# A change to a kernel

A Trainium2 kernel in Tile. Each change is traced through the code before it is run; then its result is given, and at the end why.

## The inputs

From the reference program:

~~~python
kernel_name = 'mk_xattn_ffn_d1_seqx_r2_b9cb98'
~~~

The reference program's inputs, by name, type and shape:

~~~text
x: float32 [16, 512, 512]
ctx_1024: float32 [16, 120, 512]
L0_xattn_Wq: float32 [512, 512]
L0_xattn_Wk: float32 [512, 512]
L0_xattn_Wv: float32 [512, 512]
L0_xattn_Wo: float32 [512, 512]
L0_ffn_w_gate: float32 [1536, 512]
L0_ffn_w_up: float32 [1536, 512]
L0_ffn_w_down: float32 [512, 1536]
~~~

## The kernel

This version passes the check below. Parts that the changes do not touch are left out, as marked.

~~~python
import math
from contextlib import ExitStack
import concourse.bass as bass
import concourse.tile as tile
from concourse import bass_isa, mybir
from concourse.bass import ts
from concourse._compat import with_exitstack
F32 = mybir.dt.float32
F32R = mybir.dt.float32r
I32 = mybir.dt.int32
I16 = mybir.dt.int16
U16 = mybir.dt.uint16
# ... lines 13 to 15 left out
AX = mybir.AxisListType
PSUM = bass.MemoryType.PSUM
DRAM = bass.MemoryType.DRAM
P = 128
NH = 16
DK = 32
HG = 4
LN_EPS = 1e-5
QMAX16 = 32767.0
SCALE_MIN = 1e-12
WBLOCK = 32
U16_ONE = 65536.0
SPLIT = 4096.0
# ... lines 29 to 34 stand in the diff
OVER_ALL = QMAX16 + 32.0
@with_exitstack
def tile_xattn_ffn(
    ctx: ExitStack,
    tc: tile.TileContext,
    x: bass.AP,
    cx: bass.AP,
    wq: bass.AP,
# ... lines 43 to 51 left out
    out: bass.AP,
):
    nc = tc.nc
    B, S, D = x.shape
    SK = cx.shape[1]
    FF = w_gate.shape[0]
    ND = D // P
# ... lines 59 to 65 stand in the diff
    const = ctx.enter_context(tc.tile_pool(name="const", bufs=1))
    dram = ctx.enter_context(tc.tile_pool(name="dram", bufs=1, space=DRAM))
    ident = const.tile([P, P], F32, name="ident")
    ahead = ctx.enter_context(tc.tile_pool(name="ahead", bufs=2))
    mhalf = const.tile([P, NQ], F32, name="mhalf")
# ... lines 71 to 77 stand in the diff
    x1_d = [dram.tile([NQ, P, D], F32, name=f"x1_{b}") for b in range(B)]
    g_d = dram.tile([B, P, 2, NF, S // 2], F32, name="g_d")
    B_LAST = B - 3
    u_d, p_d = (dram.tile([B - 1, P, 2, NF, S // 2], F32, name=f"{n}_d") for n in "up")
    u_last, p_last = (dram.tile([P, 2, NF, S // 2], F32, name=f"{n}_last") for n in "up")
    def row_stats(pool, t, mv, nm):
        st = pool.tile([P, 6], F32, tag="ln_st", name=f"st_{nm}", bufs=4)
        nc.vector.bn_stats(st, t)
        nc.vector.bn_aggr(mv, st)
    def inverse_std(pool, var, rstd, nm):
        ve, r0, h = (
            pool.tile([P, NQ], F32, tag=f"ln_{k}", name=f"{k}_{nm}")[:, : var.shape[1]]
            for k in ("ve", "r0", "h")
        )
        nc.gpsimd.tensor_scalar(ve, var, LN_EPS, None, ALU.add)
# ... lines 93 to 95 left out
        nc.gpsimd.tensor_scalar(h, h, -0.5, 1.5, ALU.mult, ALU.add)
        nc.gpsimd.tensor_tensor(rstd, r0, h, ALU.mult)
    class WeightBlock:
        def __init__(self, pool, bank, w, o, keep, nm):
            self.pool, self.bank, self.w, self.o, self.keep = pool, bank, w, o, keep
            self.nm, self.tag, self.I = f"{nm}_{o}", nm, w.shape[1]
        def load(self):
            self.wt = self.pool.tile(
                [P, self.I], F32, tag=f"raw_{self.tag}", name=f"wt_{self.nm}", bufs=1
            )
            nc.sync.dma_start(self.wt, self.w[ts(self.o, P), :])
        def quantize(self):
# ... lines 108 to 111 left out
            nc.vector.tensor_reduce(s, wb, AX.X, ALU.max, apply_absolute_value=True)
# ... lines 113 to 115 left out
            q = pool.tile([P, I], I16, tag=f"q_{tag}", name=f"wq_{nm}", bufs=1)
            qb = q.rearrange("p (n k) -> p n k", k=WBLOCK)
            nc.vector.tensor_tensor(
                qb, wb, r.unsqueeze(2).to_broadcast([P, nb, WBLOCK]), ALU.mult
            )
            nc.vector.tensor_scalar(q, q, 7.0, -8.0, ALU.min, ALU.max)
            nc.vector.tensor_tensor(
                wb, qb, s.unsqueeze(2).to_broadcast([P, nb, WBLOCK]), ALU.mult
            )
        def turn(self, c):
            tp = self.bank(f"tp_{self.nm}_{c}")
            for i in range(4):
                nc.tensor.transpose(tp[:, ts(i, P)], self.wt[:, ts(4 * c + i, P)], ident)
            def rest():
                hf = self.wt[:, ts(c, 512)]
                hi = hf.bitcast(I32)
                lo, mix = (
                    self.pool.tile([P, 512], F32, tag=f"rot_{k}", name=f"w{k}_{self.nm}_{c}", bufs=2)
                    for k in "ta"
                )
                nc.vector.tensor_scalar(hi, tp.bitcast(I32), HI_BITS, None, ALU.bitwise_and)
                nc.vector.tensor_tensor(lo, tp, hf, ALU.subtract)
                nc.scalar.mul(lo, lo, SPLIT)
                nc.gpsimd.tensor_tensor(mix, lo, hf, ALU.subtract)
                for k, t in enumerate((mix, lo, hf)):
                    self.keep(c, k, t)
            return rest
    with ExitStack() as at:
        p1 = at.enter_context(tc.tile_pool(name="at_1", bufs=2))
        wpool = at.enter_context(tc.tile_pool(name="at_w", bufs=1))
        p2 = at.enter_context(tc.tile_pool(name="at_2", bufs=2))
        at.enter_context(tc.manual_schedule(engines={ENG.PE, ENG.DVE, ENG.Activation}))
        ps_w = at.enter_context(tc.tile_pool(name="ps_w", bufs=3, space=PSUM))
        ps_st = at.enter_context(tc.tile_pool(name="ps_st", bufs=2, space=PSUM))
        ps_sm = at.enter_context(tc.tile_pool(name="ps_sm", bufs=1, space=PSUM))
        def load_weight(w, nm, pool):
            t = pool.tile([P, ND, D], F32, name=nm, bufs=1)
            nc.sync.dma_start(t, w.rearrange("(c p) e -> p c e", p=P))
# ... lines 154 to 165 stand in the diff
        def rotate(dst, ps, cos, sin, nm):
            n = ps.shape[1]
            v = (lambda y: y.rearrange("p (b k) -> p b k", k=SK)) if len(cos.shape) == 3 else (
                lambda y: y)
            t = p2.tile([P, S], F32, tag="rot_t", name=f"rt_{nm}")[:, :n]
            nc.vector.stream_shuffle(t, ps, pairs)
            a = p2.tile([P, S], F32, tag="rot_a", name=f"ra_{nm}")[:, :n]
            nc.vector.tensor_tensor(v(a), v(ps), cos, ALU.mult)
            nc.gpsimd.tensor_tensor(v(t), v(t), sin, ALU.mult)
            nc.gpsimd.tensor_tensor(dst, v(a), v(t), ALU.add)
        class Keys:
            def __init__(self, c):
                self.c = c
                self.cT = p1.tile([P, ND, SKC], F32, tag="cT", name=f"cT_{c}", bufs=1)
                self.vt = p1.tile([SK, BC, D], F32, tag="vt", name=f"vt_{c}")
                self.kT = p1.tile([P, NG, BC, P], F32, tag="kT", name=f"kT_{c}")
                if c == 0:
# ... lines 183 to 230 stand in the diff
                    inverse_std(p2, self.mv[:, :, 1], self.rstd, f"a_{self.b}")
            def normalize(self, q, engine=nc.gpsimd):
                xn = p2.tile([P, D], F32, tag="xn", name=f"xn_{self.b}_{q}", bufs=3)
                engine.tensor_scalar(
                    xn, self.xt[:, q, :], self.mv[:, q, 0:1], self.rstd[:, q : q + 1],
                    ALU.subtract, ALU.mult,
# ... lines 237 to 254 stand in the diff
                self.ao = p2.tile([P, NG, S], F32, tag="ao", name=f"ao_{self.b}")
                self.sm = ps_sm.tile([P, S], F32, tag="sm", name=f"sm_{self.b}")
                self.e = {}
            def scores(self, g, kT):
                b, qT = self.b, self.qs[g]
                self.st = [
                    ps_st.tile([P, 2, S], F32, tag="st", name=f"st_{b}_{g}_{i}") for i in range(2)
                ]
                for h in range(HG):
                    nc.tensor.matmul(
                        self.st[h // 2][:, h % 2, :], lhsT=kT[ts(h, DK), g, b % BC, :],
                        rhs=qT[ts(h, DK), :], start=True, stop=True, skip_group_check=True,
                    )
                self.mt = mts[(b * NG + g) % 2]
                for i in range(2):
                    nc.vector.tensor_reduce(
                        self.mt[:, 2 * i : 2 * i + 2, 0, :],
                        self.st[i].rearrange("p h (c j) -> p h c j", j=DK),
                        AX.X, ALU.max, apply_transpose=True,
                    )
                nc.vector.tensor_copy(self.mt[:, :, 1, :], self.mt[:, :, 0, :])
            def maxima(self, g):
                nm = f"{self.b}_{g}"
                tp = bank(f"tm_{nm}")[:, :P]
                nc.tensor.transpose(tp, self.mt.rearrange("p h k c -> p (h k c)"), ident)
                mx = p2.tile([P, DK], F32, tag="mx", name=f"mx_{nm}")
                nc.vector.tensor_reduce(
                    mx, tp.rearrange("p (a i) -> p i a", i=DK), AX.X, ALU.max
                )
                hl = p2.tile([P, DK], F32R, tag="mh", name=f"mh_{nm}")
                nc.vector.tensor_copy(hl, mx)
                lower_half(hl, mx, low_m)
                t = p2.tile([P, NB, DK], F32R, tag="nm", name=f"nm_{nm}", bufs=1)
                nc.vector.tensor_tensor(
                    t, hl.bitcast(F32).unsqueeze(1).to_broadcast([P, NB, DK]),
                    nrow.unsqueeze(2).to_broadcast([P, NB, DK]), ALU.mult,
                )
                self.nm = t.rearrange("p c i -> p (c i)")
            def exponentials(self, g):
                for h in range(HG):
                    nc.tensor.matmul(
                        self.st[h // 2][:, h % 2, :], lhsT=ones[ts(h, DK), :],
                        rhs=self.nm[ts(h, DK), :],
                        start=False, stop=True, skip_group_check=True,
                    )
                self.e[g] = []
                for i in range(2):
                    e = p2.tile([SK, 2, S], F32, tag="e", name=f"e_{self.b}_{g}_{i}", bufs=4)
                    nc.scalar.activation(e, self.st[i][:SK], AF.Exp)
                    self.e[g].append(e)
            def values(self, g, vt):
                b, e = self.b, self.e.pop(g)
                pv = bank(f"pv_{b}_{g}")
                for h in range(HG):
                    nc.tensor.matmul(
                        pv[ts(h, DK), :], lhsT=vt[:, b % BC, ts(g * HG + h, DK)],
                        rhs=e[h // 2][:, h % 2, :], start=True, stop=True,
                    )
                for h in range(HG):
                    nc.tensor.matmul(
                        self.sm[ts(h, DK), :], lhsT=sel[:SK, g, :], rhs=e[h // 2][:, h % 2, :],
                        start=(g == 0), stop=(g == NG - 1), skip_group_check=True,
                    )
                nc.scalar.copy(self.ao[:, g, :], pv)
            def reciprocals(self, part=slice(0, S)):
                if part.start == 0:
                    self.rc = p2.tile([P, S], F32, tag="rc", name=f"rc_{self.b}", bufs=1)
                    self.rh = p2.tile([P, S], F32R, tag="raw_wg", name=f"rh_{self.b}", bufs=1)
                nc.vector.reciprocal(self.rc[:, part], self.sm[:, part])
                nc.scalar.copy(self.rh[:, part], self.rc[:, part])
            def lower_reciprocals(self, part=slice(0, S)):
                lower_half(self.rh[:, part], self.rc[:, part], low_r)
            def divide(self, g, part=slice(0, S)):
                n = part.stop - part.start
                ps = bank(f"rp_{self.b}_{g}_{part.start}")[:, :n]
                nc.tensor.matmul(
                    ps, lhsT=rep[:, g, :], rhs=self.rh[:, part], start=True, stop=True
# ... lines 332 to 349 stand in the diff
            def end(self):
# ... lines 351 to 370 stand in the diff
        wk_sb = load_weight(wk, "wk_sb", p1)
        cos_q = p1.tile([P, S], F32, name="cos_q", bufs=1)
# ... lines 373 to 379 stand in the diff
            eye := bank("eye")[:, :P], lhsT=swap, rhs=swap, start=True, stop=True
        )
        nc.scalar.copy(ident, eye)
        sign = wpool.tile([P, 1], F32, name="sign")
        nc.vector.tensor_reduce(sign, swap, AX.X, ALU.add, negate=True)
        pairs = [i ^ 1 for i in range(32)]
        ones = wpool.tile([P, P], F32R, name="ones")
        nc.vector.tensor_scalar(ones, swap, 0.0, 1.0, ALU.mult, ALU.add)
        row = wpool.tile([P, DK], F32, name="row")
        nc.vector.tensor_reduce(
            row, ident.rearrange("p (h r) -> p r h", r=DK), AX.X, ALU.add
        )
        nrow = wpool.tile([P, NB], F32, name="nrow")
        nc.vector.tensor_tensor(nrow, row[:, :NB], row[:, NB:], ALU.add)
        nc.vector.tensor_scalar(nrow, nrow, -1.0, None, ALU.mult)
        low_m = wpool.tile([P, 1], F32, name="low_m")
        nc.vector.tensor_reduce(low_m, row[:, NB:], AX.X, ALU.add, negate=True)
        low_r = wpool.tile([P, 1], F32, name="low_r")
        nc.vector.tensor_reduce(
            low_r, row.rearrange("p (a k r) -> p k a r", k=2, r=NG)[:, 1], AX.XY, ALU.add,
            negate=True,
        )
        def lower_half(hl, t, low):
            nc.vector.scalar_tensor_tensor(
                out=hl, in0=hl.bitcast(F32), scalar=low, in1=t, op0=ALU.mult, op1=ALU.add
            )
        sel = wpool.tile([P, NG, DK], F32, name="sel")
        nc.vector.memset(sel, 0.0)
        for g in range(NG):
            nc.vector.memset(sel[:, g, :].rearrange("p (a k) -> p a k", k=NG)[:, :, g], 1.0)
        two_rows = wpool.tile([P, HG, NG], F32, name="two_rows")
        by_head = ident.rearrange("p (h r) -> p h r", r=DK)
        nc.vector.tensor_tensor(two_rows, by_head[:, :, :NG], by_head[:, :, NG : 2 * NG], ALU.add)
        rep = wpool.tile([P, NG, P], F32R, name="rep")
        for h in range(HG):
            for g in range(NG):
                nc.vector.tensor_copy(
                    rep[:, g, ts(h, DK)],
                    two_rows[:, h, g : g + 1].to_broadcast([P, DK]),
                )
        mts = [wpool.tile([P, HG, 2, NB], F32, name=f"mt{i}") for i in range(2)]
        cos_k = p1.tile([P, SK], F32, name="cos_k", bufs=1)
        sin_k = p1.tile([P, SK], F32, name="sin_k", bufs=1)
# ... lines 423 to 430 stand in the diff
            )
        first = [ahead.tile([P, 2, D], F32, tag="a", name=f"first_{i}") for i in range(2)]
        def first_tokens(q):
            t = first[q // 2][:, q % 2, :]
            nc.sync.dma_start(t, x1_d[0][q])
# ... lines 436 to 483 stand in the diff
                elif old:
                    old.values(NG - 1, keys[(b - 1) // BC].vt)
                here.exponentials(g)
                if weight and g == 2:
# ... lines 488 to 499 stand in the diff
                    for q in range(3):
                        new.normalize(q)
# ... lines 502 to 540 stand in the diff
        last.lower_reciprocals(halves[0])
        for g in range(NG):
            last.divide(g, halves[0])
# ... lines 544 to 565 stand in the diff
                idle, lhsT=ones, rhs=rep.rearrange("p g m -> p (g m)"), start=True, stop=True
            )
    H = S // 2
    N2 = NF // 2
    small = ctx.enter_context(tc.tile_pool(name="small", bufs=1, reuse_waits="tile"))
    ff = ctx.enter_context(tc.tile_pool(name="ff", bufs=1, reuse_waits="tile"))
    ps_tp = ctx.enter_context(tc.tile_pool(name="psf_tp", bufs=2, space=PSUM, reuse_waits="tile"))
    max_g = small.tile([P, NCH], F32, name="max_g")
    top_g = small.tile([P, NCH], F32, name="top_g")
    max_u = small.tile([P, NCH], F32, name="max_u")
    rows = small.tile([P, 2 * NCH], F32, name="rows")
    ones = small.tile([2, P], F32, name="ones")
# ... lines 578 to 588 stand in the diff
        nc.vector.tensor_reduce(m1, line[:n, :P], AX.X, ALU.max)
        m2 = small.tile([n, n], F32, name=f"diag_{nm}")
        nc.vector.tensor_scalar(m2, ident[:n, :n], m1, None, ALU.mult)
        every = bank(f"every_{nm}")
        nc.tensor.matmul(every[:, :n], lhsT=ones[:n, :], rhs=m2, start=True, stop=True)
        ma = small.tile([P, n], F32, name=f"most_{nm}")
        nc.vector.tensor_copy(ma, every[:, :n])
        return ma
    def scale_of(m, factor, nm):
        s = small.tile([P, 1], F32, name=f"scale_{nm}")
        nc.vector.tensor_scalar(s, m, factor, 1.0 / QMAX16, ALU.mult, ALU.mult)
        nc.vector.tensor_scalar(s, s, SCALE_MIN, None, ALU.max)
        r = small.tile([P, 1], F32, name=f"inv_{nm}")
        nc.vector.reciprocal(r, s)
        return s, r
    class Pieces:
        def __init__(self, pool, tag, shape, bufs, nm):
            self.mix, self.lo, self.hi = (
                pool.tile(shape, F32R, tag=f"{tag}{k}", name=f"{tag}{k}_{nm}", bufs=bufs)
                for k in ("m", "l", "h")
            )
        def all(self):
            return (self.mix, self.lo, self.hi)
    class Weights:
        def __init__(self, w_d, nm):
            self.w_d, self.nm, self.made = w_d, nm, {}
        def load(self, fs, ks=(0, 1, 2)):
            for f in fs:
                p = self.made.setdefault(f, {})
                for k in ks:
                    t = ff.tile([P, 512], F32R, tag=f"w{k}", name=f"{self.nm}_{f}_{k}", bufs=13)
                    nc.sync.dma_start(t.bitcast(F32), self.w_d[:, f, k, :])
                    p[k] = t
    def split_high(p, q, engine=nc.vector):
        engine.tensor_scalar(as_runs(p.hi, q), q, TO_256, TO_256, ALU.add, ALU.subtract)
    def split_low(p, q, mix=True):
        nc.vector.tensor_tensor(
            as_runs(p.lo, q), q, as_runs(p.hi, q).bitcast(F32), ALU.subtract
        )
        if mix:
            split_mix(p)
    def split_mix(p):
        nc.vector.scalar_tensor_tensor(
            out=p.mix, in0=p.lo.bitcast(F32), scalar=-SPLIT, in1=p.hi.bitcast(F32),
            op0=ALU.mult, op1=ALU.add,
# ... lines 634 to 636 left out
    def sums(ps, j, n, ks, lhs, rhs):
        for k in ks:
            for i in range(n):
                nc.tensor.matmul(
                    ps[:, j, :], lhsT=lhs(j, i)[k], rhs=rhs(j, i)[k],
                    start=(k == 0 and i == 0), stop=(k != 1 and i == n - 1),
                    skip_group_check=True,
# ... lines 644 to 657 left out
        for _ in range(n):
            nc.tensor.matmul(t[:, :P], lhsT=ident, rhs=ident, start=True, stop=True)
    with ExitStack() as gu:
        ps_mm = gu.enter_context(tc.tile_pool(name="psf_mm", bufs=3, space=PSUM, reuse_waits="tile"))
# ... lines 662 to 664 left out
        class Tokens:
# ... lines 666 to 672 left out
            def low(self, d, mix=True):
# ... lines 674 to 676 left out
            def short_mixes(self, pool, ds):
                if ds[0] == 0:
                    self.n = pool.tile([P, ND, S], I16, tag="xn", name=f"xn_{self.nm}", bufs=1)
                for d in ds:
                    nc.scalar.mul(self.n[:, d, :], self.p[d].mix.bitcast(F32), 1.0 / 256.0)
                if ds[-1] == ND - 1:
                    nc.sync.dma_start(xn_d[self.b], self.n)
            def fetch(self):
                self.room()
                nc.sync.dma_start(self.q, xq_d[self.b])
                self.n = xpool.tile([P, ND, S], I16, tag="xn", name=f"xn_{self.nm}", bufs=1)
                nc.sync.dma_start(self.n, xn_d[self.b])
            def mix(self, d):
                nc.scalar.mul(self.p[d].mix, self.n[:, d, :], 256.0)
        class Chunk:
            def __init__(self, w, x, b, f):
                self.w, self.x, self.b, self.f = w, x, b, f
                self.nm = f"{w.nm}_{b}_{f}"
            def begin(self):
                self.ps = ps_mm.tile([P, 2, S], F32, tag="mm", name=f"mm_{self.nm}")
                lhs = lambda j, d: self.w.made[2 * self.f + j][0][:, ts(d, P)]
                for d in range(ND):
                    for j in range(2):
                        nc.tensor.matmul(
                            self.ps[:, j, :], lhsT=lhs(j, d), rhs=self.x.p[d].mix,
                            start=(d == 0), stop=(d == ND - 1), skip_group_check=True,
                        )
            def divide(self):
                nc.scalar.mul(self.ps, self.ps, MIXED)
            def rest(self):
                for j in range(2):
                    sums(
                        self.ps, j, ND, (1, 2),
                        lambda j, d: {k: p[:, ts(d, P)] for k, p in self.w.made[2 * self.f + j].items()},
                        lambda j, d: self.x.p[d].all(),
                    )
            def out(self, dst):
                self.t = xpool.tile([P, 2, 2, H], F32, tag="t", name=f"t_{self.nm}", bufs=3)
                nc.scalar.copy(self.t, halves(self.ps))
                nc.sync.dma_start(part(dst, self.b, self.f), self.t)
            def largest(self, maxes, **how):
                i = self.b * N2 + self.f
                nc.vector.tensor_reduce(maxes[:, i : i + 1], self.t, AX.XYZ, ALU.max, **how)
# ... lines 720 to 724 left out
        xs = {0: Tokens(0, "g")}
        def load(b):
            xs[b] = Tokens(b, "g")
            xs[b].x1 = wp.tile([P, NQ, D], F32, tag="x1t", name=f"x1t_{b}", bufs=1)
            nc.sync.dma_start(xs[b].x1, x1_d[b].rearrange("q p d -> p q d"))
        wg.load(range(4), (0,))
# ... lines 731 to 737 stand in the diff
            nc.vector.tensor_scalar(
                xs[0].q[:, 2 * i : 2 * i + 2], t.rearrange("p q (d t) -> p q d t", t=P),
                r_x, None, ALU.mult,
            )
        def normalize(b, qs):
            for q in qs:
                nc.gpsimd.tensor_scalar(
                    xs[b].x1[:, q, :], xs[b].x1[:, q, :],
                    ln_mv[:, b, q, 0:1], ln_rstd[:, b, q : q + 1], ALU.subtract, ALU.mult,
                )
        def quantize(b):
            xi = wp.tile([P, NQ * D], I16, tag="xi", name=f"xi_{b}")
            nc.scalar.activation(
                xi, xs[b].x1.rearrange("p q d -> p (q d)"), AF.Copy, scale=r_x
# ... lines 752 to 754 left out
        def up_weight(o):
            keep = lambda c, k, t: nc.sync.dma_start(wu_d[:, o, k, :], t)
            w = WeightBlock(wp, bank, w_up, o, keep, "wu")
            rest = []
            return [
                w.load, w.quantize, lambda: rest.append(w.turn(0)), lambda: rest.pop()()
            ]
        def down_weight(o):
            keep = lambda c, k, t: nc.sync.dma_start(
                wd_d[:, 4 * c : 4 * c + 4, k, ts(o, P)], t.rearrange("p (i q) -> p i q", q=P)
            )
            w = WeightBlock(wp, bank, w_down, o, keep, "wd")
            rest = []
            def turn(c):
                if rest:
                    rest.pop()()
                if c < NF // 4:
                    rest.append(w.turn(c))
            return [w.load, w.quantize, *(lambda c=c: turn(c) for c in range(NF // 4 + 1))]
        for d in range(ND):
            xs[0].high(d, nc.vector if d < 2 else nc.gpsimd)
            xs[0].low(d)
        normalize(1, range(NQ))
        xs[0].keep()
        nc.vector.tensor_scalar(s_xw, s_x, WHOLE, None, ALU.mult)
        order = [B - 1, B - 2, *range(B - 2)]
        chunks = [Chunk(wg, b, b, f) for b in range(B) for f in range(N2)]
        chunks += [Chunk(wu, b, b, f) for b in order for f in range(N2)]
        xu = {}
        turns = []
        def tokens_of(i):
            b = chunks[i].b
            return xs[b] if i < NCH or b in order[:2] else xu[b]
        def step(i, before=None, middle=None, after=None):
            nxt = chunks[i + 1] if i + 1 < len(chunks) else None
# ... lines 790 to 817 left out
        for b in range(B):
            for f in range(N2):
# ... lines 820 to 830 left out
                def after():
                    if b == 0:
                        high = {1: ((0, nc.vector), (1, nc.gpsimd), (2, nc.gpsimd)), 2: ((3, nc.vector),)}
                        low = {1: (0,), 2: (1, 2), 3: (3,)}
                    else:
                        high = {k: ((2 * k, nc.gpsimd), (2 * k + 1, nc.gpsimd)) for k in (0, 1)}
                        low = {k + 1: (k,) for k in range(ND)}
# ... lines 838 to 923 left out
        at = small.tile([P, 8], mybir.dt.uint32, name="at")
        here = small.tile([P, 1], F32, name="here")
# ... lines 926 to 946 left out
        for k in range(NCH):
# ... lines 948 to 995 left out
            if k == 2:
# ... lines 997 to 1002 left out
                low = small.tile([P, 1], F32, name="low")
# ... lines 1004 to 1020 left out
    with ExitStack() as dn:
# ... lines 1022 to 1052 left out
        class Unit:
# ... lines 1054 to 1082 left out
            def low(self, g):
# ... lines 1084 to 1097 left out
            def load(self):
                self.x1 = ahead.tile([P, 2, D], F32, tag="a", name=f"x1_{self.nm}")
                nc.sync.dma_start(
                    self.x1,
                    x1_d[self.b][2 * self.h : 2 * self.h + 2].rearrange("q p d -> p q d"),
                )
# ... lines 1104 to 1123 left out
        def unit(n):
            u = us[n]
            nxt = us[n + 1] if n + 1 < len(us) else None
# ... lines 1127 to 1189 left out
        with tc.If(nc.values_load(again[0:1, 0:1], min_val=0, max_val=1)):
            every = [(b, h, f) for b, h in units for f in range(0, NF, 4)]
            max_p = small.tile([P, len(every)], F32, name="max_p")
            for i, unit_f in enumerate(every):
                p, _ = factors(*unit_f)
# ... lines 1195 to 1238 left out
def kernel(**inputs):
# ... lines 1240 to 1248 left out
    for name, a in given.items():
        a = _np.ascontiguousarray(a)
        arrays[f"in_{name}_dram"] = a
        args.append(nc.dram_tensor(f"in_{name}_dram", a.shape, _mybir.dt.from_np(a.dtype), kind="ExternalInput").ap())
    for i, (shape, dtype) in enumerate(_OUTS):
        dt = _mybir.dt.from_np(_np.dtype(dtype))
        args.append(nc.dram_tensor(f"out_{i}_dram", shape, dt, kind="ExternalOutput").ap())
# ... lines 1256 to 1260 left out
~~~

## The check

Each version is built for the chip and then run in the instruction-level simulator with its race detector on. The run must end, and the outputs must be finite and agree with the reference within bounds. A version can fail by a data race, a semaphore race, a deadlock, NaN or inf, wrong values, a read of memory that it has not written, or a refusal by the build. The simulator fills memory that was never written with NaN and refuses most reads of bytes that still belong to an earlier tile. Tile gives a tile its slot at its first write; tiles of one tag take their slots in the order in which the code first writes them, while other ready work may be reordered; a deadlock over slots is found when the kernel is built.

## Change 1, to the kernel above

~~~diff
--- before.py
+++ after.py
@@ -29,6 +29,7 @@
 MIXED = 1.0 / (SPLIT + 1.0)
 WHOLE = (SPLIT + 1.0) / SPLIT
 HI_BITS = -4096
+LARGEST = 3.0e38
 TO_256 = 1.5 * 2.0 ** 31
 P_LEAST = 0.29
 OVER = 1.0 + 1e-5
@@ -59,7 +60,7 @@
     NF = FF // P
     NQ = S // P
     NG = NH // HG
-    BC = 4
+    BC = 2
     SKC = BC * SK
     NCH = B * (NF // 2)
     qk_scale = 1.0 / math.sqrt(DK)
@@ -71,7 +72,7 @@
     nc.vector.memset(mhalf, -0.5)
     ln_mv = const.tile([P, B, NQ, 2], F32, name="ln_mv")
     ln_rstd = const.tile([P, B, NQ], F32, name="ln_rstd")
-    max_x = const.tile([P, B * NQ], F32, name="max_x")
+    ends_x = const.tile([P, B, NQ, 2], F32, name="ends_x")
     xq_d = [dram.tile([P, NQ, ND, P], I16, name=f"xq_{b}") for b in range(B)]
     xn_d = [dram.tile([P, ND, S], I16, name=f"xn_{b}") for b in range(B)]
     wg_d, wu_d, wd_d = (dram.tile([P, NF, 3, D], F32, name=f"w{k}_d") for k in "gud")
@@ -154,12 +155,12 @@
             return t
         def bank(nm):
             return ps_w.tile([P, 512], F32, tag="w", name=nm)
-        def transposed(src, rows, dst, nm):
+        def transposed(src, rows, dst, ps):
             n = src.shape[1] // P
-            tp = bank(f"tp_{nm}").rearrange("p (n r) -> p n r", r=P)
+            tp = ps.rearrange("p (n r) -> p n r", r=P)
             for i in range(n):
                 nc.tensor.transpose(tp[:, i, :rows], src[:, ts(i, P)], ident[:rows, :rows])
-            nc.scalar.copy(dst, tp[:, :n, :rows])
+            return lambda: nc.scalar.copy(dst, tp[:, :n, :rows])
         swap = wpool.tile([P, P], F32, name="swap")
         nc.sync.dma_start(swap, rope_swap)
         NB = S // DK
@@ -183,48 +184,47 @@
                     self.ct = p1.tile([SK, BC, D], F32, tag="vt", name="ct_0")
                     for i in range(BC):
                         nc.sync.dma_start(self.ct[:, i, :], cx[i])
-                self.parts = [
-                    (f, i) for f in (self.context, self.value, self.key) for i in range(BC)
-                ]
-            def go_on(self, n):
-                for _ in range(n):
-                    if self.parts:
-                        f, i = self.parts.pop(0)
-                        f(i)
-            def context(self, i):
+                self.parts = [(f, i) for f in (self.context, self.value) for i in range(BC)]
+                self.parts += [(self.key, g) for g in range(NG)]
+            def go_on(self, ps=None):
+                f, i = self.parts.pop(0)
+                return f(i, bank("kv") if ps is None else ps)
+            def context(self, i, ps):
                 if self.c == 0:
                     ct = self.ct[:, i, :]
                 else:
                     ct = p1.tile([SK, D], F32, tag="ct", name=f"ct_{self.c}_{i}")
                     nc.sync.dma_start(ct, cx[self.c * BC + i])
-                transposed(ct, SK, self.cT[:, :, ts(i, SK)], f"c_{self.c}_{i}")
-            def value(self, i):
-                ps = bank(f"vp_{self.c}_{i}")
+                return transposed(ct, SK, self.cT[:, :, ts(i, SK)], ps)
+            def value(self, i, ps):
                 for d in range(ND):
                     nc.tensor.matmul(
                         ps[:SK], lhsT=self.cT[:, d, ts(i, SK)], rhs=wv_sb[:, d, :],
                         start=(d == 0), stop=(d == ND - 1),
                     )
-                nc.scalar.copy(self.vt[:, i, :], ps[:SK])
-            def key(self, g):
-                ps = bank(f"kp_{self.c}_{g}")[:, :SKC]
+                return lambda: nc.scalar.copy(self.vt[:, i, :], ps[:SK])
+            def key(self, g, ps):
+                ps = ps[:, :SKC]
                 for d in range(ND):
                     nc.tensor.matmul(
                         ps, lhsT=wk_sb[:, d, ts(g, P)], rhs=self.cT[:, d, :],
                         start=(d == 0), stop=(d == ND - 1),
                     )
                 bc = lambda t: t.unsqueeze(1).to_broadcast([P, BC, SK])
-                rotate(self.kT[:, g, :, :SK], ps, bc(cos_k), bc(sin_k), f"k_{self.c}_{g}")
-                nc.gpsimd.tensor_copy(self.kT[:, g, :, SK:], self.kT[:, g, :, : P - SK])
+                def rest():
+                    rotate(self.kT[:, g, :, :SK], ps, bc(cos_k), bc(sin_k), f"k_{self.c}_{g}")
+                    nc.gpsimd.tensor_copy(self.kT[:, g, :, SK:], self.kT[:, g, :, : P - SK])
+                return rest
         class Element:
             def __init__(self, b):
                 self.b = b
-                self.xt = p2.tile([P, NQ, D], F32, tag="xt", name=f"xt_{b}", bufs=4)
-                nc.sync.dma_start(self.xt, x[b].rearrange("(q p) d -> p q d", p=P))
+                self.load("xt")
                 self.mv = p2.tile([P, NQ, 2], F32, tag="mv", name=f"mv_{b}")
                 self.rstd = p2.tile([P, NQ], F32, tag="rstd", name=f"rstd_{b}")
-                self.xnT = p1.tile([P, ND, S], F32, tag="xnT", name=f"xnT_{b}")
-                self.qs, self.xn = [], {}
+                self.qs, self.qp, self.xn, self.up = [], {}, {}, {}
+            def load(self, nm):
+                self.xt = p2.tile([P, NQ, D], F32, tag="xt", name=f"{nm}_{self.b}", bufs=3)
+                nc.sync.dma_start(self.xt, x[self.b].rearrange("(q p) d -> p q d", p=P))
             def stats(self, q):
                 row_stats(p2, self.xt[:, q, :], self.mv[:, q, :], f"a_{self.b}_{q}")
                 if q == NQ - 1:
@@ -237,18 +237,45 @@
                 )
                 self.xn[q] = xn
             def turn(self, q):
-                transposed(self.xn.pop(q), P, self.xnT[:, :, ts(q, P)], f"x_{self.b}_{q}")
+                if q == 0:
+                    self.mix, self.lo, self.hi = self.pieces = [
+                        p1.tile([P, ND, S], F32R, tag=f"xn{k}", name=f"xn{k}_{self.b}", bufs=1)
+                        for k in "mlh"
+                    ]
+                full = self.xn[q].rearrange("p (d r) -> p d r", r=P)
+                transposed(self.xn[q], P, full, bank(f"tp_{self.b}_{q}"))()
+                self.up[q] = p2.tile([P, ND, P], F32, tag="xu", name=f"xu_{self.b}_{q}")
+                nc.vector.tensor_scalar(
+                    self.up[q].bitcast(I32), full.bitcast(I32), HI_BITS, None, ALU.bitwise_and
+                )
+            def halve(self, q):
+                m, l, h = (t[:, :, ts(q, P)] for t in self.pieces)
+                full = self.xn.pop(q).rearrange("p (d r) -> p d r", r=P)
+                nc.scalar.copy(h, self.up[q])
+                nc.gpsimd.tensor_tensor(l, full, h.bitcast(F32), ALU.subtract)
+            def mixed(self, q):
+                m, l, h = (t[:, :, ts(q, P)] for t in self.pieces)
+                low = self.up.pop(q)
+                nc.scalar.mul(low, l.bitcast(F32), -SPLIT)
+                nc.gpsimd.tensor_tensor(m, low, h.bitcast(F32), ALU.add)
+            def query_sums(self, g, ks):
+                for k in ks:
+                    for d in range(ND):
+                        nc.tensor.matmul(
+                            self.qp[g], lhsT=wq_pieces[k][:, d, ts(g, P)],
+                            rhs=self.pieces[k][:, d, :], start=(k == 0 and d == 0),
+                            stop=(k != 1 and d == ND - 1), skip_group_check=True,
+                        )
             def query(self, g):
-                nm = f"{self.b}_{g}"
-                ps = bank(f"qp_{nm}")
-                for d in range(ND):
-                    nc.tensor.matmul(
-                        ps, lhsT=wq_sb[:, d, ts(g, P)], rhs=self.xnT[:, d, :],
-                        start=(d == 0), stop=(d == ND - 1),
-                    )
+                self.qp[g] = bank(f"qp_{self.b}_{g}")
+                self.query_sums(g, (0,))
+                nc.scalar.mul(self.qp[g], self.qp[g], MIXED)
+            def query_rest(self, g):
+                self.query_sums(g, (1, 2))
                 def rest():
+                    nm = f"{self.b}_{g}"
                     qT = p1.tile([P, S], F32, tag="qT", name=f"qT_{nm}", bufs=5)
-                    rotate(qT, ps, cos_q, sin_q, f"q_{nm}")
+                    rotate(qT, self.qp.pop(g), cos_q, sin_q, f"q_{nm}")
                     self.qs.append(qT)
                 return rest
             def attend(self):
@@ -332,18 +359,23 @@
                 )
                 ao = self.ao[:, g, part]
                 nc.vector.tensor_tensor(ao, ps, ao, ALU.mult)
-            def output(self, q):
-                ps = bank(f"op_{self.b}_{q}")
+            def output(self, q, ps=None):
+                ps = bank(f"op_{self.b}_{q}") if ps is None else ps
                 for g in range(NG):
                     nc.tensor.matmul(
                         ps, lhsT=self.ao[:, g, ts(q, P)], rhs=wo_sb[:, g, :],
                         start=(g == 0), stop=(g == NG - 1),
                     )
-                def rest():
-                    b, x1 = self.b, self.xt[:, q, :]
-                    nc.vector.tensor_tensor(x1, ps, x1, ALU.add)
+                b, x1 = self.b, self.xt[:, q, :]
+                def add():
+                    nc.vector.tensor_tensor_reduce(
+                        out=x1, in0=ps, in1=x1, scale=1.0, scalar=-LARGEST, op0=ALU.add,
+                        op1=ALU.max, accum_out=ends_x[:, b, q, 0:1],
+                    )
+                def stats():
                     row_stats(p2, x1, ln_mv[:, b, q, :], f"f_{b}_{q}")
-                return rest
+                    nc.vector.tensor_reduce(ends_x[:, b, q, 1:2], x1, AX.X, ALU.min)
+                return add, stats
             def inverse(self, q=slice(0, NQ)):
                 b = self.b
                 inverse_std(p2, ln_mv[:, b, q, 1], ln_rstd[:, b, q], f"f_{b}_{q.start}")
@@ -351,20 +383,6 @@
                 b = self.b
                 engine = nc.scalar if b == B - 1 else nc.sync
                 engine.dma_start(x1_d[b].rearrange("q p d -> p q d"), self.xt)
-            def end_normalize(self, q, engine=nc.gpsimd):
-                b = self.b
-                xn = p2.tile([P, D], F32, tag="xn", name=f"xn1_{b}_{q}", bufs=3)
-                engine.tensor_scalar(
-                    xn, self.xt[:, q, :], ln_mv[:, b, q, 0:1], ln_rstd[:, b, q : q + 1],
-                    ALU.subtract, ALU.mult,
-                )
-                self.xn[q] = xn
-            def largest(self, q):
-                i = self.b * NQ + q
-                nc.vector.tensor_reduce(
-                    max_x[:, i : i + 1], self.xn.pop(q), AX.X, ALU.max,
-                    apply_absolute_value=True,
-                )
         keys = {0: Keys(0)}
         wv_sb = load_weight(wv, "wv_sb", p1)
         el = {0: Element(0)}
@@ -373,7 +391,8 @@
         sin_q = p1.tile([P, S], F32, name="sin_q", bufs=1)
         nc.sync.dma_start(cos_q, rope_cos)
         nc.sync.dma_start(sin_q, rope_sin)
-        wq_sb = load_weight(wq, "wq_sb", p1)
+        wq_sb, wq_up = (p2.tile([P, ND, D], F32, tag="ao", name=f"wq{i}") for i in range(2))
+        nc.sync.dma_start(wq_sb, wq.rearrange("(c p) e -> p c e", p=P))
         el[1] = Element(1)
         wo_sb = load_weight(wo, "wo_sb", wpool)
         nc.tensor.matmul(
@@ -423,8 +442,19 @@
         def tables():
             nc.vector.tensor_copy(cos_k, cos_q[:, :SK])
             nc.vector.tensor_scalar(sin_k, sin_q[:, :SK], sign, None, ALU.mult)
-            nc.vector.tensor_scalar_mul(cos_q, cos_q, qk_scale)
-            nc.vector.tensor_scalar(sin_q, sin_q, sign, qk_scale, ALU.mult, ALU.mult)
+            nc.vector.tensor_scalar_mul(cos_q, cos_q, qk_scale * WHOLE)
+            nc.vector.tensor_scalar(sin_q, sin_q, sign, qk_scale * WHOLE, ALU.mult, ALU.mult)
+        wq_pieces = [p1.tile([P, ND, D], F32R, name=f"wq_{k}", bufs=1) for k in "mlh"]
+        def query_weight(d):
+            m, l, h = (t[:, d, :] for t in wq_pieces)
+            nc.vector.tensor_scalar(
+                wq_up[:, d, :].bitcast(I32), wq_sb[:, d, :].bitcast(I32), HI_BITS, None,
+                ALU.bitwise_and,
+            )
+            nc.scalar.copy(h, wq_up[:, d, :])
+            nc.gpsimd.tensor_tensor(l, wq_sb[:, d, :], h.bitcast(F32), ALU.subtract)
+            nc.scalar.mul(l, l.bitcast(F32), SPLIT)
+            nc.gpsimd.tensor_tensor(m, l.bitcast(F32), h.bitcast(F32), ALU.subtract)
         def gate_weight(o):
             return WeightBlock(
                 p2, bank, w_gate, o, lambda c, k, t: nc.sync.dma_start(wg_d[:, o, k, :], t), "wg"
@@ -436,48 +466,92 @@
             nc.gpsimd.tensor_scalar(
                 t, t, ln_mv[:, 0, q, 0:1], ln_rstd[:, 0, q : q + 1], ALU.subtract, ALU.mult
             )
-            transposed(t, P, t.rearrange("p (d t) -> p d t", t=P), f"first_{q}")
+            transposed(t, P, t.rearrange("p (d t) -> p d t", t=P), bank(f"first_{q}"))()
+        def go_on(n):
+            for _ in range(n):
+                keys[0].go_on()()
         for q in range(NQ):
             el[0].stats(q)
-        keys[0].go_on(2 * BC)
+        go_on(2 * BC)
         tables()
         for q in range(NQ):
             el[0].normalize(q, nc.vector)
             el[0].turn(q)
+            el[0].halve(q)
+        for q in range(NQ):
+            query_weight(q)
+        for q in range(NQ):
+            el[0].mixed(q)
         for q in range(NQ):
             el[1].stats(q)
-        keys[0].go_on(BC)
+        go_on(NG)
+        el[0].query(0)
         for g in range(NG):
-            rest = el[0].query(g)
-            el[1].normalize(g, nc.vector)
-            el[1].turn(g)
-            rest()
+            if g < NG - 1:
+                el[0].query(g + 1)
+            el[1].normalize(g, nc.vector) if g < 3 else None
+            el[0].query_rest(g)()
+        for q in range(NQ):
+            el[1].turn(q)
+            if q == 0:
+                el[1].normalize(3, nc.vector)
+            else:
+                el[1].halve(q - 1)
+        for q in range(NQ - 2):
+            el[1].mixed(q)
         for b in range(B):
-            here, nxt, old, older = (el.get(b + i) for i in (0, 1, -1, -2))
+            here, nxt, old = (el.get(b + i) for i in (0, 1, -1))
             if b + 2 < B:
                 el[b + 2] = Element(b + 2)
             new = el.get(b + 2)
             weight = gate_weight(b - 1) if 1 <= b <= NF else None
-            if b % BC == 1 and b // BC + 1 < B // BC:
+            if b % BC == 0 and b // BC + 1 < B // BC:
                 keys[b // BC + 1] = Keys(b // BC + 1)
             kvs = keys.get(b // BC + 1)
+            if old:
+                old.load("xr")
+            if nxt:
+                nxt.halve(NQ - 1)
+                nxt.mixed(NQ - 2)
+                nxt.mixed(NQ - 1)
+            here.attend()
             for g in range(NG):
+                here.scores(g, keys[b // BC].kT)
+                soon, late = [], []
                 if g == 0:
-                    here.attend()
-                    if older:
-                        for q in range(3):
-                            older.end_normalize(q)
-                here.scores(g, keys[b // BC].kT)
-                rest = []
-                if g < 3:
+                    if kvs:
+                        kvs.go_on()()
+                        late.append(kvs.go_on())
+                    elif nxt:
+                        nxt.query(0)
+                        nxt.query(1)
+                        late.append(nxt.query_rest(0))
+                if g == 1:
+                    first_bank = bank("kv") if kvs else None
                     if nxt:
-                        rest.append(nxt.query((0, 2, 3)[g]))
-                elif old:
-                    rest.append(old.output(2))
+                        nxt.query(2)
+                    if kvs:
+                        soon.append(kvs.go_on(first_bank))
+                    if nxt:
+                        late.append(nxt.query_rest(2))
+                if g == 2:
+                    first_bank = bank("op") if old else None
+                    if nxt:
+                        nxt.query(3)
+                    if old:
+                        add, stats = old.output(0, first_bank)
+                        soon.append(add)
+                        late.append(stats)
+                    if nxt:
+                        late.append(nxt.query_rest(3))
+                if g == 3 and old:
+                    late += old.output(2)
+                for f in soon:
+                    f()
                 here.maxima(g)
                 if g == 1 and old:
                     old.lower_reciprocals()
-                for f in rest:
+                for f in late:
                     f()
                 if g > 0:
                     here.values(g - 1, keys[b // BC].vt)
@@ -488,12 +562,6 @@
                     weight.load()
                 if weight and g == 3:
                     weight.quantize()
-                if older and g == 0:
-                    older.largest(0)
-                    older.end_normalize(3)
-                if older and g == 2:
-                    for q in range(1, NQ):
-                        older.largest(q)
                 if new and g == 2:
                     for q in range(NQ):
                         new.stats(q)
@@ -502,39 +570,51 @@
                 if b == B - 1:
                     first_tokens(g)
                 if g == 0:
+                    if nxt and kvs:
+                        nxt.query(0)
+                        nxt.query(1)
                     if old:
                         old.reciprocals()
+                    if nxt and kvs:
+                        nxt.query_rest(0)()
                     if nxt:
-                        nxt.query(1)()
+                        nxt.query_rest(1)()
                 if g == 1 and old:
                     for i in range(2):
                         old.divide(i)
-                if g < 2 and kvs:
-                    kvs.go_on(2)
+                if g == 1 and kvs:
+                    kvs.go_on()()
                 if g == 1 and old:
                     for i in range(2, NG):
                         old.divide(i)
                 if g == 2 and old:
-                    for q in range(2):
-                        old.output(q)()
+                    for f in old.output(1):
+                        f()
                 if g == 3:
                     if new:
                         new.turn(0)
                         new.normalize(3)
                     if old:
-                        old.output(3)()
+                        for f in old.output(3):
+                            f()
                         old.end()
                         old.inverse()
                     if new:
                         new.turn(1)
+                        new.halve(0)
                     if weight:
                         rest = weight.turn(0)
                     if new:
                         new.turn(2)
+                        new.halve(1)
+                        new.mixed(0)
                         new.turn(3)
+                        new.halve(2)
+                        new.mixed(1)
                     if weight:
                         rest()
-        old, last = el[B - 2], el[B - 1]
+        last = el[B - 1]
+        last.load("xr")
         halves = [slice(i * S // 2, (i + 1) * S // 2) for i in range(2)]
         last.values(NG - 1, keys[(B - 1) // BC].vt)
         last.reciprocals(halves[0])
@@ -544,22 +624,18 @@
         last.reciprocals(halves[1])
         last.lower_reciprocals(halves[1])
         rest = last.output(0)
-        for q in range(NQ):
-            old.end_normalize(q)
-            old.largest(q)
         for g in range(NG):
             last.divide(g, halves[1])
         for q in range(NQ):
-            rest()
+            for f in rest:
+                f()
             last.inverse(slice(q, q + 1))
             if q < NQ - 1:
                 rest = last.output(q + 1)
-            if q > 0:
-                last.end_normalize(q - 1, nc.vector)
-                last.largest(q - 1)
         last.end()
-        last.end_normalize(NQ - 1, nc.vector)
-        last.largest(NQ - 1)
+        spread = lambda t: t.to_broadcast([P, B, NQ, 2])
+        nc.vector.tensor_tensor(ends_x, ends_x, spread(ln_mv[:, :, :, 0:1]), ALU.subtract)
+        nc.vector.tensor_tensor(ends_x, ends_x, spread(ln_rstd.unsqueeze(3)), ALU.mult)
         idle = bank("idle_0")
         for _ in range(18):
             nc.tensor.matmul(
@@ -578,11 +654,11 @@
     size = dict(apply_absolute_value=True)
     def bank(nm):
         return ps_tp.tile([P, 512], F32, tag="tp", name=nm)
-    def over_all(parts, nm):
+    def over_all(parts, nm, **how):
         n = len(parts)
         m = small.tile([P, n], F32, name=f"part_{nm}")
         for i, t in enumerate(parts):
-            nc.vector.tensor_reduce(m[:, i : i + 1], t, AX.X, ALU.max)
+            nc.vector.tensor_reduce(m[:, i : i + 1], t, AX.X, ALU.max, **how)
         line = bank(f"line_{nm}")
         nc.tensor.transpose(line[:n, :P], m, ident)
         m1 = small.tile([n, 1], F32, name=f"one_{nm}")
@@ -731,7 +807,7 @@
         wg.load(range(4), (1, 2))
         wg.load(range(4, 8))
         load(1)
-        s_x, r_x = scale_of(over_all([max_x], "x"), 1.0, "x")
+        s_x, r_x = scale_of(over_all([ends_x.rearrange("p b q k -> p (b q k)")], "x", **size), 1.0, "x")
         s_xw = small.tile([P, 1], F32, name="s_xw")
         xs[0].room()
         for i, t in enumerate(first):
~~~

### Trace

1. The diff, in order.
   - Constants: LARGEST is added. BC goes from 4 to 2, which shrinks `cT`, `vt`, `kT` and SKC. `max_x` becomes `ends_x` [P,B,NQ,2].
   - `transposed` takes a PSUM bank and returns its copy. Keys parts become 2 context, 2 value and 4 key.
   - Element: `xt` bufs go from 4 to 3, with a reload named "xr". `xnT` is replaced by F32R pieces `xnm/xnl/xnh` (bufs=1). A new tag `xu` holds `self.up[q]`. New methods are `load`, `halve`, `mixed`, `query_sums` and `query_rest`.
   - Output: `tensor_tensor_reduce` plus a min reduce into `ends_x`. `end_normalize` and `largest` are removed.
   - `wq_sb` and `wq_up` take tag `ao`, and `wq_pieces` are new. cos/sin are scaled by WHOLE.
   - The prologue, main loop and tail are reordered. `over_all` gets `**how`.

2. Sizes. The transposes of 4 blocks into a 512-wide bank, together with the use of `ND` and `NQ` as the count, give NQ = ND = 4 with S = D = 512. NG = 16/4 = 4. PSUM: `ps_w` 3 banks, `ps_st` 2 tiles of 2 banks, `ps_sm` 1, in all 8 banks, unchanged.

3. Does Keys run out of parts, or leave some behind? There are 2+2+4 = 8 parts. With `kvs`, each b calls `go_on` twice at g=0 and twice at g=1, so 4. Over BC = 2 trips that is 8. At b=0: contexts 0 and 1, then values 0 and 1. At b=1: keys 0 to 3. `keys[1]` is first used at b=2. For b = B-2 and B-1 `kvs` is None, and at b = B-2 `elif nxt` issues queries 0 and 1. The count closes.

4. Do the three "w" banks jam in a loop trip? At g=0 with `kvs` and `old` the order is kv, kv, tm, pv, qp0, qp1. The second kv bank is emptied by its `late` part, which stands before qp0 in the code. At g=1, qp2 is written before `first_bank`, so it takes pv's slot; kv takes qp0's once the rotation is done, and tm takes qp1's. qp2, kv and tm make three, and kv is emptied by `soon` before pv. The banks are free in time.

5. Query accumulation. `start=(k == 0 and d == 0)` opens the group. ACT scales by MIXED, then pieces 1 and 2 add with start=False. The Trainium skill states for PSUM that ScalarE writes leave the written bits alone and that a later matmul without the first flag adds onto engine-written data where the bit is set. The bits are set by piece 0, so the scaled sum is kept. Each group has its own bank.

6. `xt` with 3 slots: xt_0, xt_1, xt_2, xt_3, xr_0, xt_4, xr_1. xt_3 takes xt_0's slot after its normalization. xr_0 takes xt_1's, xt_4 takes xt_2's, xr_1 takes xt_3's, and xt_5 takes xr_0's after the store in `end`. No tile is needed while its successor is being written. `qT` with 5 slots: four of `here` plus nxt's q0; q1 waits on `scores(0)`, q2 on `scores(1)`, q3 on `scores(2)`, all issued earlier.

7. Tag `xu`. `self.up[q] = p2.tile([P, ND, P], F32, tag="xu", name=f"xu_{self.b}_{q}")` names no bufs, so it takes the pool's: `p2 = at.enter_context(tc.tile_pool(name="at_2", bufs=2))`. The tile is written by DVE in `turn` and read by ACT in `halve` (`nc.scalar.copy(h, self.up[q])`). In `mixed` it is written again by ACT (`nc.scalar.mul(low, l.bitcast(F32), -SPLIT)`) and read by GpSimd. Its slot is released only after all of these. How many are alive at once?

8. Main loop first. At g=3: turn 0, turn 1, halve 0, turn 2, halve 1, mixed 0, turn 3, halve 2, mixed 1. up[2] on DVE waits for mixed(0). On ACT, between turn(2)'s copy and mixed(0) there is only halve(1), which reads up[1], already present. So mixed(0) runs and up[2] follows. up[3] waits for mixed(1), before which ACT needs only up[2]. up[2] and up[3] are then finished at the start of the next b by `nxt.halve(NQ - 1)`, `mixed(NQ - 2)` and `mixed(NQ - 1)`. Two slots suffice there.

9. Prologue, el[0]: `for q in range(NQ): normalize, turn(q), halve(q)`, then `query_weight` four times, and only then `for q in range(NQ): el[0].mixed(q)`. Trip q=0: up[0] takes slot 0. q=1: up[1] takes slot 1. q=2: DVE's `bitwise_and` into up[2] needs a slot, and both belong to tiles whose `mixed` has not been issued.

10. Could ACT reach mixed(0) regardless? The block has `tc.manual_schedule(engines={ENG.PE, ENG.DVE, ENG.Activation})`, which sets those three queues in the code's order; the hand-split `rest` closures rely on that. ACT order: turn(2)'s copy, halve(2)'s copy, turn(3)'s copy, halve(3)'s copy, the `query_weight` copies and muls, then mixed(0)'s mul. halve(2)'s copy reads up[2]. So up[2] (DVE) waits for the release of up[0], that waits for mixed(0)'s mul (ACT), that stands behind halve(2)'s copy (ACT), and that waits for up[2]. This is a cycle. GpSimd cannot break it: its last read of up[0] in mixed(0) also follows the mul. The Trainium skill describes ScalarE's and VectorE's queues as strict FIFO, so the chip would not pass over the blocked copy either.

11. el[1] repeats it: turn 0 to turn 3 with halve 0 to 2, then mixed(0) and mixed(1) after the loop. halve(2) needs up[2], which needs mixed(0). It is the same cycle, later.

12. `xn` with 3 slots: in el[1], normalize(3) on DVE waits for halve(0) to release xn_1_0. halve(0) needs only up[0], the turn(1) copy before it, and GpSimd, so it moves. In the main loop normalize(3) is on GpSimd ahead of halve(0)'s subtract. GpSimd is not in the manual set, so ready work can go first. No certain fault here.

13. `ends_x`: output 0 to 3 of each element writes both ends, `inverse` writes `ln_rstd`, and the tail combines them after the last element. `tensor_tensor_reduce` has one PSUM input and one SBUF input, as VectorE allows. `wq_sb` and `wq_up` fill the two `ao` slots, and ao_0 is written only after `query_weight`. Both are closed. The total of SBUF cannot be formed from the printed lines.

14. Weighing: the only fault found is the `xu` cycle of steps 9 and 10. It does not depend on timing, given program order on ACT and DVE, and it is met before any query of el[0]. A slot deadlock is found at the build. The remaining doubt is how strictly the manual order binds ACT, since letting mixed(0) move ahead would dissolve it. The forecast is a deadlock.

Verdict before the run: it deadlocks (chance of passing: 13 in 100).

### Result

The version deadlocked.

~~~text
DeadlockException: Deadlock detected!
Tile xu_0_2_308 (needed by I-309, InstTensorScalarPtr from kernel.py::248) is waiting for a slot of tag 'xu' of pool 'at_2' (bufs=2); all of that tag's slots are held by xu_0_0_284, xu_0_1_296.
Tile xt_3_893 (needed by I-894, InstDMACopy from kernel.py::227) is waiting for a slot of tag 'xt' of pool 'at_2' (bufs=3); all of that tag's slots are held by xt_0_155, xt_1_168, xt_2_558.
Tile ct_2_0_1376 (needed by I-1377, InstDMACopy from kernel.py::197) is waiting for a slot of tag 'ct' of pool 'at_1' (bufs=2); all of that tag's slots are held by ct_1_0_583, ct_1_1_591.
If the tiles on a line above must be live at the same time, raise bufs= for their tag or give some of them another tag.
  line 1332, in kernel: with _tile.TileContext(nc) as tc:
~~~

## Why change 1 failed

Another version passed the same check. Against the failing version (the hunks that bear on the fault; 5 others are left out):

~~~diff
--- before.py
+++ after.py
@@ -476,11 +476,12 @@
         tables()
         for q in range(NQ):
             el[0].normalize(q, nc.vector)
+            if q > 1:
+                el[0].mixed(q - 2)
             el[0].turn(q)
             el[0].halve(q)
-        for q in range(NQ):
             query_weight(q)
-        for q in range(NQ):
+        for q in range(2, NQ):
             el[0].mixed(q)
         for q in range(NQ):
             el[1].stats(q)
@@ -489,16 +490,14 @@
         for g in range(NG):
             if g < NG - 1:
                 el[0].query(g + 1)
-            el[1].normalize(g, nc.vector) if g < 3 else None
+            el[1].normalize(g, nc.vector)
             el[0].query_rest(g)()
         for q in range(NQ):
+            if q > 1:
+                el[1].mixed(q - 2)
             el[1].turn(q)
-            if q == 0:
-                el[1].normalize(3, nc.vector)
-            else:
+            if q > 0:
                 el[1].halve(q - 1)
-        for q in range(NQ - 2):
-            el[1].mixed(q)
         for b in range(B):
             here, nxt, old = (el.get(b + i) for i in (0, 1, -1))
             if b + 2 < B:
~~~

The tag `xu` names no `bufs`, so `self.up[q] = p2.tile([P, ND, P], F32, tag="xu", ...)` gets two slots from `tile_pool(name="at_2", bufs=2)`. In the prologue, `turn(q)` and `halve(q)` run for q = 0 to 3 before any `mixed(q)`, and `mixed` holds the last accesses to `up[q]`.

up[0] and up[1] fill both slots. The DVE `bitwise_and` of turn(2) then needs a third, as the message says: `xu_0_2_308` waits, held by `xu_0_0_284` and `xu_0_1_296`. Freeing up[0] needs the ACT multiply in mixed(0), which the code places after halve(2)'s `nc.scalar.copy(h, self.up[q])`, and that copy reads up[2].

The deciding rule is from code and message: a slot is freed only after its tile's last access, and `manual_schedule` names DVE and Activation.

The `xt` and `ct` lines are likely consequences: el[0]'s last normalization, which reads xt_0, stands behind the blocked DVE instruction, and the transposes that read `ct_1_0` and `ct_1_1` come later still in the code's order.

The repair puts `el[0].mixed(q - 2)` before `el[0].turn(q)`, so up[0] is finished before up[2] is written; `el[1].mixed(q - 2)` does the same for the second element. That removes the cycle.

On a chip. The build stops while the instructions are being ordered, so no program exists and nothing reaches a chip.

The trace in hindsight. The forecast was right. Steps 9 and 10 decided it: two `xu` slots, three tiles wanted, and mixed(0) behind halve(2) on ACT; the message names the same tag, waiter and holders. Step 10 rested on a guess about `manual_schedule`, whose body is not printed; the deadlock settles step 14's doubt about how strictly it binds ACT. Step 11's second cycle, in el[1], is not run, since the build stopped at `xu_0_2_308`; the passing version lacks it, because `el[1].mixed(q - 2)` now precedes `el[1].turn(q)`. Step 8's finding that the main loop's order suffices with two slots is not tested by this run either, since the build stopped at a prologue tile.

To carry over. When a change splits per-index work into stages that share a rotating tag, count the tiles opened before the first one's last access. Then check whether that access stands, on a manually ordered engine, behind a read of the tile still waiting for a slot.
